# A change to a kernel

A Trainium2 kernel in Tile for eight cores. Each change is traced through the code before it is run; then its result is given, and at the end why.

## The reference

~~~python
import numpy as np
import jax
import jax.numpy as jnp
def _softmax(x, axis=-1):
    return jax.nn.softmax(x, axis=axis)
def _gelu(x):
    return jax.nn.gelu(x, approximate=True)
def _silu(x):
    return jax.nn.silu(x)
def _sigmoid(x):
    return jax.nn.sigmoid(x)
def _layernorm(x, axis=-1, eps=1e-05):
    m = jnp.mean(x, axis=axis, keepdims=True)
    v = jnp.var(x, axis=axis, keepdims=True)
    return (x - m) / jnp.sqrt(v + eps)
def _scatter_add(tgt, idx, src, axis=0):
    return tgt.at[idx].add(src)
def _segment_sum(src, seg, n):
    return jax.ops.segment_sum(src, seg, n)
kernel_name = 'mk_adj_resnorm_d1_adj_r2_cd0312'
def setup_float32(seed: int=0):
    np.random.seed(seed)
    _w = jnp.asarray
    def _rec_inputs():
        import jax
        import jax.numpy as jnp
        _gk = jax.random.key(0)
        x = -0.000929 + 1 * jax.random.normal(jax.random.fold_in(_gk, 1), (2048, 256), jnp.float32)
        _a = jax.random.bernoulli(jax.random.fold_in(_gk, 2), 0.00390625, (2048, 2048))
        _af = _a.astype(jnp.float32)
        _af = _af * jax.random.uniform(jax.random.fold_in(_gk, 3), (2048, 2048), jnp.float32, 0.05, 5.22011)
        adj = _af
        return (x, adj)
    x, adj = _rec_inputs()
    def _L0_gnn_setup():
        import jax, jax.numpy as jnp
        import numpy as np
        N = 1024
        HID = 256
        H = 8
        key = jax.random.key(0)
        ks = jax.random.split(key, 8)
        x = jax.random.normal(ks[0], (N, HID), dtype=jnp.float32)
        sp = jax.random.normal(ks[1], (N, N), dtype=jnp.float32)
        zero_mask = jax.random.uniform(ks[2], (N, N)) < 0.2
        spatial_encoding = jnp.where(zero_mask, 0.0, sp)
        edge_encoding = jax.random.normal(ks[3], (N, N), dtype=jnp.float32)
        s = 1.0 / np.sqrt(HID)
        Wq = jax.random.normal(ks[4], (HID, HID * H), dtype=jnp.float32) * s
        Wk = jax.random.normal(ks[5], (HID, HID * H), dtype=jnp.float32) * s
        Wv = jax.random.normal(ks[6], (HID, HID * H), dtype=jnp.float32) * s
        Wout = jax.random.normal(ks[7], (HID * H, HID), dtype=jnp.float32) * (1.0 / np.sqrt(HID * H))
        return {'x': x, 'spatial_encoding': spatial_encoding, 'edge_encoding': edge_encoding, 'Wq': Wq, 'Wk': Wk, 'Wv': Wv, 'Wout': Wout}
    _L0_gnn_all = _L0_gnn_setup()
    _L0_gnn_in = {k: v for k, v in _L0_gnn_all.items() if k in ('Wq', 'Wk', 'Wv', 'Wout')}
    del _L0_gnn_all
    return {'x': x, 'adj': adj, 'L0_gnn_Wq': _L0_gnn_in['Wq'], 'L0_gnn_Wk': _L0_gnn_in['Wk'], 'L0_gnn_Wv': _L0_gnn_in['Wv'], 'L0_gnn_Wout': _L0_gnn_in['Wout']}
def reference_float32(x, adj, L0_gnn_Wq, L0_gnn_Wk, L0_gnn_Wv, L0_gnn_Wout):
    import jax
    import jax.numpy as jnp
    def _L0_gnn_ref(x, spatial_encoding, edge_encoding, Wq, Wk, Wv, Wout):
        import jax, jax.numpy as jnp
        import numpy as np
        N = 1024
        HID = 256
        H = 8
        n, d = x.shape
        h = Wq.shape[1] // d
        scale = d ** (-0.5)
        q = (x @ Wq).reshape(h, n, d)
        k = (x @ Wk).reshape(h, n, d)
        v = (x @ Wv).reshape(h, n, d)
        a = jnp.einsum('hnd,hmd->hnm', q, k) * scale
        a = a + spatial_encoding + edge_encoding
        mask = spatial_encoding == 0.0
        a = jnp.where(mask, -1000000.0, a)
        a = jax.nn.softmax(a, axis=-1)
        a = jnp.where(mask, 0.0, a)
        out = jnp.einsum('hnm,hmd->hnd', a, v)
        out = out.transpose(1, 0, 2).reshape(n, h * d)
        return out @ Wout
    x = _layernorm(x + _L0_gnn_ref(x, adj, adj, L0_gnn_Wq, L0_gnn_Wk, L0_gnn_Wv, L0_gnn_Wout), axis=-1)
    return x
_drawn_inputs = setup_float32
def setup_float32(seed=0):
    import zlib
    import numpy as np
    out = dict(_drawn_inputs(seed))
    spreads = {}
    factors = {}
    for name, (base, spread) in spreads.items():
        noise = np.random.default_rng([zlib.crc32(name.encode()), seed]).standard_normal(out[name].shape)
        drawn = base * np.exp(spread * noise) if base else spread * noise
        out[name] = jnp.asarray(drawn.astype(out[name].dtype))
    for name, factor in factors.items():
        out[name] = (out[name] * factor).astype(out[name].dtype)
    return out
def setup_inputs():
    return {k: jnp.asarray(v).astype(jnp.bfloat16) for k, v in setup_float32(0).items()}
def reference(**inputs):
    out = reference_float32(**{k: v.astype(jnp.float32) for k, v in inputs.items()})
    return jax.tree.map(lambda v: v.astype(jnp.bfloat16), out)
~~~

## The kernel

This version passes the check below.

~~~python
from contextlib import ExitStack
import concourse.bass as bass
from concourse import mybir
from concourse.masks import make_identity
CORES = ("core_a", "core_b", "hbm")
BF = mybir.dt.bfloat16
F32 = mybir.dt.float32
ALU = mybir.AluOpType
ACTF = mybir.ActivationFunctionType
AX = mybir.AxisListType
PE = mybir.EngineType.PE
DVE = mybir.EngineType.DVE
ACT = mybir.EngineType.Activation
SP = mybir.EngineType.SP
POOL = mybir.EngineType.Pool
SAFE = 34.0
def input_shard_spec():
    return {
        "x": (CORES, None),
    }
def kernel(tc, ins, outs):
    nc = tc.nc
    x, adj = ins["x"], ins["adj"]
    wq, wk, wv, wout = (ins["L0_gnn_W" + n] for n in ("q", "k", "v", "out"))
    out = outs[0]
    BLOCKS = [(0, 0, 4), (1, 0, 4), (2, 0, 4), (3, 0, 3), (3, 3, 1)]
    NB = 4
    with ExitStack() as st:
        const = st.enter_context(tc.sbuf_pool(name="const", bufs=1))
        work = st.enter_context(tc.sbuf_pool(name="work", bufs=2))
        ps = st.enter_context(tc.psum_pool(name="ps", bufs=4))
        pacc = st.enter_context(tc.psum_pool(name="pacc", bufs=1))
        early_stack = ExitStack()
        early = early_stack.enter_context(tc.sbuf_pool(name="early", bufs=1))
        dram = st.enter_context(tc.tile_pool(name="dram", bufs=1, space=bass.MemoryType.DRAM))
        xd = dram.tile([2048, 256], BF, name="xd")
        st.enter_context(tc.manual_schedule(engines={PE, ACT, DVE, SP, POOL}))
        nc.scalar.preload_act_table_set("natural_log_exp_and_others")
        ident = const.tile([128, 128], BF, name="ident")
        make_identity(nc, ident[:])
        xs = early.tile([128, 2, 256], BF, name="xs")
        nc.sync.dma_start(out=xs[:], in_=x.rearrange("(h p) k -> p h k", p=128))
        W = {n: early.tile([128, 2, 2048], BF, name="w" + n) for n in "kqv"}
        wdram = {"k": wk, "q": wq, "v": wv}
        def load_w(n, half, lo=0, hi=1024):
            cols = slice(half * 1024 + lo, half * 1024 + hi)
            nc.sync.dma_start(out=W[n][:, :, cols], in_=wdram[n].rearrange("(h p) c -> p h c", p=128)[:, :, cols])
        adjt = [pool.tile([128, 2048], BF, name=f"adj{t}") for t, pool in enumerate((early, const))]
        def load_adj(t):
            rows = adj[bass.ds(pid * 256 + t * 128, 128), :]
            if t == 0:
                nc.sync.dma_start(out=adjt[0][:], in_=rows)
            else:
                rows = rows.rearrange("(b s q) m -> s b q m", b=2, s=4)
                for s in range(4):
                    nc.sync.dma_start(out=adjt[1][32 * s : 32 * s + 32, :], in_=rows[s])
        load_w("k", 0, 0, 256)
        load_w("k", 0, 256, 1024)
        load_w("k", 1)
        load_w("q", 0)
        pid = nc.sync.partition_id()
        load_w("q", 1)
        load_adj(0)
        load_w("v", 0, 0, 512)
        load_w("v", 0, 512, 1024)
        load_w("v", 1)
        wo = early.tile([128, 2, 256], BF, name="wo")
        nc.sync.dma_start(out=wo[:], in_=wout[bass.ds(pid * 256, 256), :].rearrange("(h p) k -> p h k", p=128))
        load_adj(1)
        xl = const.tile([64, 3, 256], BF, name="xl")
        nc.sync.dma_start(out=xl[:], in_=x[0:192, :].rearrange("(b w) k -> w b k", w=64))
        x64 = const.tile([128, 256], BF, name="x64")
        xsend = const.tile([128, 4, 256], BF, name="xsend")
        zw = early.tile([128, 512], BF, name="zw")
        nc.gpsimd.memset(zw[:], 0.0)
        eps = const.tile([128, 1], F32, name="eps")
        nc.vector.memset(eps[:], 1e-5)
        warm = ps.tile([128, 512], F32, name="warm", tag="s")
        for _ in range(2):
            nc.tensor.matmul(warm[:], zw[:, 0:128], zw[:], start=True, stop=True)
        sel = const.tile([128, 3, 128], BF, name="sel")
        nc.gpsimd.memset(sel[:], 0.0)
        s16 = early.tile([128, 16], BF, name="s16")
        with nc.allow_low_precision(reason="exact 0/1"):
            nc.vector.tensor_reduce(
                out=s16[:], in_=ident[:].rearrange("k (R p) -> k p R", p=16), axis=AX.X, op=ALU.add
            )
        for s in range(3):
            nc.gpsimd.tensor_copy(sel[:, s, 16 * s : 16 * s + 16], s16[:])
        nc.gpsimd.memset(x64[:], 0.0)
        nc.sync.dma_start(out=x64[0:64], in_=x[192:256, :])
        nc.sync.dma_start(out=xsend[64:128], in_=x.rearrange("(t p) k -> p t k", p=64))
        xT = [const.tile([128, 256], BF, name=f"xT{kc}") for kc in range(2)]
        for kc in range(2):
            pt = ps.tile([128, 256], BF, name="pt", tag="s")
            for h in range(2):
                nc.tensor.transpose(pt[:, h * 128 : h * 128 + 128], xs[:, h, kc * 128 : kc * 128 + 128], ident[:])
            if kc == 1:
                nc.scalar.copy(xT[kc][:], pt[:])
            else:
                nc.vector.tensor_copy(xT[kc][:], pt[:])
        wsend = const.tile([128, 2, 16, 64], BF, name="wsend")
        wsend1 = const.tile([128, 4, 512], BF, name="wsend1")
        every = const.tile([128, 2, 8, 16, 64], BF, name="every")
        every1 = const.tile([128, 8, 4, 16, 2, 16], BF, name="every1")
        precv = const.tile([64, 3, 8, 256], BF, name="precv")
        precv3 = const.tile([128, 3, 256], BF, name="precv3")
        precv4 = const.tile([128, 256], BF, name="precv4")
        ylast = const.tile([16, 8, 256], BF, name="ylast")
        yx = const.tile([128, 32, 256], BF, name="yx")
        yall = yx[0:64].rearrange("p (b R) k -> p b R k", b=NB)
        xall = yx[64:128].rearrange("p (R t) k -> p R (t k)", R=8)
        QT = const.tile([128, 2, 16, 8, 16], BF, name="QT")
        KT = const.tile([128, 2, 8, 256], BF, name="KT")
        VT = early.tile([128, 2, 8, 256], BF, name="VT")
        V = const.tile([128, 16, 257], BF, name="V")
        nc.gpsimd.memset(V[:, :, 256:257], 1.0)
        wn, nms = {}, {}
        def gate_dve(t):
            tt = const.tile([128, 2048], BF, name="tt")
            nc.vector.tensor_scalar(tt[:], adjt[t][:], 0.0, -1.0e30, ALU.is_equal, ALU.mult)
            yield
            nc.vector.tensor_tensor(adjt[t][:], tt[:], adjt[t][:], ALU.add)
            yield
            m1 = tt
            nc.vector.tensor_tensor(m1[:, 0:1024], adjt[t][:, 0:1024], adjt[t][:, 1024:2048], ALU.max)
            nc.vector.tensor_tensor(m1[:, 0:512], m1[:, 0:512], m1[:, 512:1024], ALU.max)
            yield
            nc.vector.tensor_tensor(m1[:, 0:256], m1[:, 0:256], m1[:, 256:512], ALU.max)
            mx = work.tile([128, 1], F32, name="mx")
            nc.vector.tensor_reduce(out=mx[:], in_=m1[:, 0:256], axis=AX.X, op=ALU.max)
            nm = nms[t] = work.tile([128, 1], F32, name="nm")
            nc.vector.tensor_scalar(nm[:], mx[:], -5.0e5, -2.0, ALU.max, ALU.mult)
            yield
        def gate_exp(t, g, lo=0, hi=4):
            if (g, lo) == (0, 0):
                wn[t] = [work.tile([128, 4, 256], BF, name=f"wn{i}") for i in range(2)]
            nc.scalar.activation(
                out=wn[t][g][:, lo:hi], in_=adjt[t][:].rearrange("n (r j) -> n j r", j=8)[:, 4 * g + lo : 4 * g + hi, :],
                func=ACTF.Exp, bias=nms[t][:], scale=2.0,
            )
        def gate_transpose_pe():
            pt = ps.tile([128, 8, 128], BF, name="ptw", tag="s")
            for c in range(8):
                nc.tensor.transpose(pt[:, c, :], wn[0][0][:, c // 2, (c % 2) * 128 : (c % 2) * 128 + 128], ident[:])
            nc.scalar.copy(
                wsend[:, :, 0:8, :].rearrange("p b c w -> p c b w"), pt[:].rearrange("p c (b w) -> p c b w", b=2)
            )
        def transpose32(dst, src):
            nc.vector.transpose(
                dst.rearrange("p u c n -> p c u n"), src.rearrange("n j (h u m) -> n (j h) u m", h=2, u=4)
            )
        def gate_transpose_dve():
            w0 = early.tile([128, 4, 8, 32], BF, name="w0")
            for i in range(2):
                transpose32(w0[:, :, 4 * i : 4 * i + 4, :], wn[0][1][:, 2 * i : 2 * i + 2])
            for d in range(4):
                for n in range(4):
                    u = (n + d) % 4
                    nc.gpsimd.tensor_copy(
                        wsend[32 * u : 32 * u + 32, n // 2, 8:16, 32 * (n % 2) : 32 * (n % 2) + 32],
                        w0[32 * n : 32 * n + 32, u],
                    )
        banks = {"n": 0}
        def bank(shape):
            banks["n"] += 1
            if banks["n"] % 2:
                return ps.tile(shape, F32, name="pp", tag="s")
            return pacc.tile(shape, F32, name="pa", tag=f"acc{banks['n'] // 2 % 4}")
        def project(n, j, on_act):
            if n == "q":
                for dc in range(2):
                    pp = bank([128, 256])
                    for kc in range(2):
                        nc.tensor.matmul(
                            pp[:], W[n][:, kc, j * 256 + dc * 128 : j * 256 + dc * 128 + 128], xT[kc][:],
                            start=(kc == 0), stop=(kc == 1),
                        )
                    dst = QT[:, dc].rearrange("d B R (l j) -> d R B l j", j=8)[:, :, :, :, j]
                    src = pp[:].rearrange("d (R B l) -> d R B l", R=8, B=16)
                    if dc == 0 or on_act:
                        nc.scalar.copy(dst, src)
                    else:
                        nc.vector.tensor_copy(dst, src)
                return
            if (n, j) == ("k", 0):
                pps = [bank([128, 256]) for _ in range(2)]
                for kc in range(2):
                    for dc in range(2):
                        nc.tensor.matmul(
                            pps[dc][:], W[n][:, kc, dc * 128 : dc * 128 + 128], xT[kc][:],
                            start=(kc == 0), stop=(kc == 1),
                        )
                nc.scalar.copy(KT[:, 0, 0, :], pps[0][:])
                nc.vector.tensor_copy(KT[:, 1, 0, :], pps[1][:])
                return
            pp = bank([128, 2, 256])
            for dc in range(2):
                for kc in range(2):
                    nc.tensor.matmul(
                        pp[:, dc, :], W[n][:, kc, j * 256 + dc * 128 : j * 256 + dc * 128 + 128], xT[kc][:],
                        start=(kc == 0), stop=(kc == 1),
                    )
            dst = (KT if n == "k" else VT)[:, :, j, :]
            if on_act:
                nc.scalar.copy(dst, pp[:])
            else:
                nc.vector.tensor_copy(dst, pp[:])
        ssq = {"k": W["k"], "q": W["q"]}
        norms = {n: const.tile([128, 2048], BF, name="norm" + n) for n in "kq"}
        sums = const.tile([128, 64], F32, name="sums")
        tops = const.tile([32, 64], F32, name="tops")
        top = const.tile([32, 2], F32, name="top")
        tops_all = const.tile([32, 8, 2], F32, name="tops_all")
        nc.gpsimd.memset(tops[:], 0.0)
        def square(n, dc, eng):
            v = KT[:, dc].rearrange("d j r -> d (j r)") if n == "k" else QT[:, dc].rearrange("d B R q -> d (B R q)")
            eng.tensor_tensor(ssq[n][:, dc], v, v, ALU.mult)
        def add_squares(n, eng):
            eng.tensor_tensor(norms[n][:], ssq[n][:, 0], ssq[n][:, 1], ALU.add)
        def longest(i, n, pool):
            for c in range(4):
                tr = pool.tile([128, 512], BF, name="tr")
                nc.vector.transpose(tr[:], norms[n][:, 512 * c : 512 * c + 512])
                yield
                nc.vector.tensor_reduce(
                    out=sums[:, 16 * c : 16 * c + 16], in_=tr[:].rearrange("p (c i) -> p c i", i=32), axis=AX.X, op=ALU.add
                )
                yield
            for u in range(1, 4):
                nc.vector.tensor_tensor(sums[0:32], sums[0:32], sums[32 * u : 32 * u + 32], ALU.add)
            nc.vector.tensor_reduce(out=tops[:, 32 * i : 32 * i + 1], in_=sums[0:32], axis=AX.X, op=ALU.max)
            yield
        def project_v2(mp, on_act):
            pp = bank([128, 2, 256])
            for h in range(2):
                for dc in range(2):
                    nc.tensor.matmul(
                        pp[:, h, :], VT[:, dc, mp, h * 128 : h * 128 + 128], wo[:, dc, :],
                        start=(dc == 0), stop=(dc == 1),
                    )
            if on_act:
                nc.scalar.copy(V[:, 2 * mp : 2 * mp + 2, 0:256], pp[:])
            else:
                nc.vector.tensor_copy(V[:, 2 * mp : 2 * mp + 2, 0:256], pp[:])
        with tc.collective(
            replica_groups=[list(range(8))], shared_outs=[every[:], every1[:], precv[:], precv3[:], yx[:], precv4[:], ylast[:], tops_all[:]], sems=16
        ) as cc:
            sems = list(cc.sems)
            def send(out_ap, in_ap, acquire, **kw):
                sem = sems.pop(0)
                inc = cc.remote_dma_broadcast_einops(out_ap, in_ap, remote_sem=sem, **kw)
                cc.wait_inc(sem, inc, acquire=[acquire])
            def gather_w(*parts):
                sem, inc, acquire = sems.pop(0), 0, []
                for b, mcs in parts:
                    dst = every[:, b, :, mcs, :]
                    inc += cc.remote_dma_broadcast_einops(
                        dst.rearrange("p R c n -> p R (c n)"), wsend[:, b, mcs, :].rearrange("p c n -> p (c n)"),
                        remote_sem=sem, repeat="R p e -> S p R e",
                    )
                    acquire.append(dst)
                cc.wait_inc(sem, inc, acquire=acquire)
            def guard():
                yield from longest(0, "k", work)
                yield from longest(1, "q", work)
                tt = work.tile([32, 64], F32, name="topst")
                nc.vector.transpose(tt[:], tops[:])
                nc.vector.tensor_reduce(out=top[:], in_=tt[:].rearrange("p (i c) -> p i c", i=2), axis=AX.X, op=ALU.max)
                send(tops_all[:], top[:], tops_all[:], repeat="R p f -> S p R f")
                send(xall, xsend[64:128].rearrange("p t k -> p (t k)"), xall, repeat="R p f -> S p R f")
                yield
            def safe_flag():
                pr = work.tile([32, 8], F32, name="pr")
                nc.vector.tensor_tensor(pr[:], tops_all[:, :, 0], tops_all[:, :, 1], ALU.mult)
                worst = work.tile([32, 1], F32, name="worst")
                nc.vector.tensor_reduce(out=worst[:], in_=pr[:], axis=AX.X, op=ALU.max)
                ok = work.tile([32, 1], mybir.dt.int32, name="ok")
                nc.vector.tensor_scalar(ok[:], worst[:], SAFE * SAFE * 256.0, None, ALU.is_le)
                return ok
            def recompute():
                wbuf = every[:].rearrange("p b R c n -> p (b R c n)")
                wview = {}
                for i, (n, w) in enumerate((("q", wq), ("k", wk), ("v", wv))):
                    wview[n] = wbuf[:, 4096 * i : 4096 * i + 4096].rearrange("p (h c) -> p h c", h=2)
                    nc.scalar.dma_start(out=wview[n], in_=w.rearrange("(h p) c -> p h c", p=128))
                wo_all = wbuf[:, 12288:16384].rearrange("p (g e) -> p g e", g=16)
                nc.scalar.dma_start(out=wo_all, in_=wout.rearrange("(g p) e -> p g e", p=128))
                nc.scalar.dma_start(
                    out=xd.rearrange("(R t p) k -> p (R t) k", R=8, t=4), in_=yx[64:128]
                )
                vt = every1[:].rearrange("p R s c b q -> p (R s c b q)")[:, 0:4096].rearrange("p (c j r) -> p c j r", c=2, j=8)
                with tc.sbuf_pool(name="slow", bufs=1) as slow:
                    yacc = slow.tile([128, 16, 256], F32, name="yacc")
                    nc.vector.memset(yacc[:], 0.0)
                    with tc.For_i(0, 8, 1) as h:
                        xh = slow.tile([128, 2, 256], BF, name="xh")
                        nc.scalar.dma_start(
                            out=xh[:], in_=xd.rearrange("(R h p) k -> R p h k", R=8, h=2)[bass.ds(h, 1)]
                        )
                        xt = slow.tile([128, 2, 256], BF, name="xt")
                        for kc in range(2):
                            pt = ps.tile([128, 256], BF, name="xpt", tag="s")
                            for i in range(2):
                                nc.tensor.transpose(
                                    pt[:, 128 * i : 128 * i + 128], xh[:, i, 128 * kc : 128 * kc + 128], ident[:]
                                )
                            nc.vector.tensor_copy(xt[:, kc], pt[:])
                        with tc.For_i(0, 8, 1) as j:
                            for n in "qkv":
                                for dc in range(2):
                                    pp = ps.tile([128, 256], F32, name="spp", tag="s")
                                    for kc in range(2):
                                        nc.tensor.matmul(
                                            pp[:], wview[n][:, kc, bass.ds(j * 256 + dc * 128, 128)], xt[:, kc],
                                            start=(kc == 0), stop=(kc == 1),
                                        )
                                    if n == "q":
                                        nc.vector.tensor_copy(
                                            QT[:, dc].rearrange("d B R (l j) -> d R B l j", j=8)[:, :, :, :, bass.ds(j, 1)],
                                            pp[:].rearrange("d (R B l o) -> d R B l o", R=8, B=16, o=1),
                                        )
                                    else:
                                        nc.vector.tensor_copy(
                                            (KT[:] if n == "k" else vt)[:, dc, bass.ds(j, 1), :],
                                            pp[:].rearrange("d (o r) -> d o r", o=1),
                                        )
                        with tc.For_i(0, 16, 1) as mc:
                            pp = ps.tile([128, 256], F32, name="spp2", tag="s")
                            for dc in range(2):
                                nc.tensor.matmul(
                                    pp[:], vt[:, dc].rearrange("d j r -> d (j r)")[:, bass.ds(mc * 128, 128)],
                                    wo_all[:, bass.ds(h * 2 + dc, 1)].rearrange("d o e -> d (o e)"),
                                    start=(dc == 0), stop=(dc == 1),
                                )
                            nc.vector.tensor_copy(
                                V[:, bass.ds(mc, 1), 0:256], pp[:].rearrange("m (o e) -> m o e", o=1)
                            )
                        with tc.For_i(0, 16, 1) as B:
                            at = slow.tile([128, 2048], BF, name="at")
                            nc.scalar.dma_start(
                                out=at[:], in_=adj.rearrange("(R B q) m -> B R q m", R=8, B=16)[bass.ds(B, 1)]
                            )
                            atj = at[:].rearrange("n (r j) -> n j r", j=8)
                            a = slow.tile([128, 8, 256], F32, name="a")
                            with tc.For_i(0, 4, 1) as g:
                                sp = ps.tile([128, 2, 256], F32, name="ssp", tag="s")
                                for dc in range(2):
                                    nc.tensor.matmul(
                                        sp[:], QT[:, dc, bass.ds(B, 1)].rearrange("d o R q -> d (o R q)"),
                                        KT[:, dc, bass.ds(g * 2, 2), :], start=(dc == 0), stop=(dc == 1),
                                    )
                                nc.vector.tensor_scalar(a[:, bass.ds(g * 2, 2), :], sp[:], 1.0 / 16.0, None, ALU.mult)
                            nc.vector.scalar_tensor_tensor(a[:], atj, 2.0, a[:], ALU.mult, ALU.add)
                            mk = slow.tile([128, 8, 256], BF, name="mk")
                            nc.vector.tensor_scalar(mk[:], atj, 0.0, None, ALU.not_equal)
                            nc.vector.tensor_tensor(a[:], a[:], mk[:], ALU.mult)
                            nc.vector.tensor_scalar(mk[:], atj, 0.0, -1.0e6, ALU.is_equal, ALU.mult)
                            nc.vector.tensor_tensor(a[:], a[:], mk[:], ALU.add)
                            am = slow.tile([128, 1], F32, name="am")
                            nc.vector.tensor_reduce(out=am[:], in_=a[:], axis=AX.XY, op=ALU.max, negate=True)
                            nc.scalar.activation(out=a[:], in_=a[:], func=ACTF.Exp, bias=am[:], scale=1.0)
                            nc.vector.tensor_scalar(mk[:], atj, 0.0, None, ALU.not_equal)
                            nc.vector.tensor_tensor(
                                at[:], a[:].rearrange("n j r -> n (j r)"), mk[:].rearrange("n j r -> n (j r)"), ALU.mult
                            )
                            gt = slow.tile([128, 16, 128], BF, name="gt")
                            with tc.For_i(0, 16, 1) as mc:
                                pt = ps.tile([128, 128], BF, name="spt", tag="s")
                                nc.tensor.transpose(pt[:], at[:, bass.ds(mc * 128, 128)], ident[:])
                                nc.vector.tensor_copy(gt[:, bass.ds(mc, 1)], pt[:].rearrange("m (o n) -> m o n", o=1))
                            acc = ps.tile([128, 257], F32, name="sacc", tag="s")
                            for mc in range(16):
                                nc.tensor.matmul(acc[:], gt[:, mc], V[:, mc, :], start=(mc == 0), stop=(mc == 15))
                            rr = slow.tile([128, 1], F32, name="srr")
                            nc.vector.tensor_scalar(rr[:], acc[:, 256:257], 1e-30, None, ALU.max)
                            nc.vector.reciprocal(rr[:], rr[:])
                            yb = yacc[:, bass.ds(B, 1)].rearrange("n o e -> n (o e)")
                            nc.vector.scalar_tensor_tensor(yb, acc[:, 0:256], rr[:], yb, ALU.mult, ALU.add)
                    with tc.For_i(0, 16, 1) as B:
                        xr = slow.tile([128, 256], BF, name="xr")
                        nc.scalar.dma_start(out=xr[:], in_=xd.rearrange("(R B q) k -> B R q k", R=8, B=16)[bass.ds(B, 1)])
                        y = slow.tile([128, 256], F32, name="ys")
                        nc.vector.tensor_tensor(y[:], yacc[:, bass.ds(B, 1)].rearrange("n o e -> n (o e)"), xr[:], ALU.add)
                        o = slow.tile([128, 256], BF, name="os")
                        for _ in layernorm(y[:], 128, o[:]):
                            pass
                        nc.scalar.dma_start(out=out.rearrange("(R B q) k -> B R q k", R=8, B=16)[bass.ds(B, 1)], in_=o[:])
            def statistics(y, rows):
                stt = work.tile([128, 6], F32, name="stt")
                nc.vector.bn_stats(stt[0:rows], y)
                mv = work.tile([128, 2], F32, name="mv")
                nc.vector.bn_aggr(mv[0:rows], stt[0:rows])
                return mv
            def inverse_root(mv, rows):
                ri = work.tile([128, 1], F32, name="ri")
                nc.scalar.activation(out=ri[0:rows], in_=mv[0:rows, 1:2], func=ACTF.Ln, bias=eps[0:rows], scale=1.0)
                nc.scalar.activation(out=ri[0:rows], in_=ri[0:rows], func=ACTF.Exp, scale=-0.5)
                return ri
            def layernorm(y, rows, dst):
                mv = statistics(y, rows)
                yield
                ri = inverse_root(mv, rows)
                yield
                nc.vector.tensor_scalar(dst, y, mv[0:rows, 0:1], ri[0:rows], ALU.subtract, ALU.mult)
            for j in range(8):
                project("k", j, j % 2 == 0)
            square("k", 1, nc.gpsimd)
            for j in range(2):
                project("q", j, False)
            square("k", 0, nc.vector)
            for _ in gate_dve(0):
                pass
            for j in range(2, 8):
                project("q", j, True)
            square("q", 1, nc.gpsimd)
            for j in range(8):
                project("v", j, j < 4)
                if j == 3:
                    gate_exp(0, 0)
                    gate_exp(0, 1)
            square("q", 0, nc.vector)
            add_squares("k", nc.gpsimd)
            g1 = gate_dve(1)
            for mp in range(8):
                project_v2(mp, mp != 1)
                if mp == 1:
                    gate_transpose_pe()
                    gather_w((0, slice(0, 8)))
                    add_squares("q", nc.vector)
                if mp == 2:
                    gate_transpose_dve()
                    gather_w((0, slice(8, 16)))
                    gather_w((1, slice(0, 16)))
            early_stack.close()
            late_stack = st.enter_context(ExitStack())
            loop = late_stack.enter_context(tc.sbuf_pool(name="loop", bufs=6, reuse_waits="tile"))
            late = late_stack.enter_context(tc.sbuf_pool(name="late", bufs=1, reuse_waits="tile"))
            psend = late.tile([128, 15, 256], BF, name="psend")
            plast = late.tile([128, 256], BF, name="plast")
            ysend = late.tile([64, NB, 256], BF, name="ysend")
            items = []
            for bi, (b, s0, ns) in enumerate(BLOCKS):
                per = 512 // (128 * ns) if ns in (1, 2, 4) else 1
                for m0 in range(0, 16, per):
                    items.append((bi, list(range(m0, m0 + per))))
            es, ptiles, accs = {}, {}, {}
            def scores(k):
                bi, mcs = items[k]
                b, s0, ns = BLOCKS[bi]
                n = 128 * ns
                sp = ps.tile([128, len(mcs), n], F32, name="sp", tag="s")
                for i, mc in enumerate(mcs):
                    for dc in range(2):
                        nc.tensor.matmul(
                            sp[:, i, :], KT[:, dc, mc // 2, (mc % 2) * 128 : (mc % 2) * 128 + 128],
                            QT[:, dc, 4 * b + s0 : 4 * b + s0 + ns].rearrange("d B R q -> d (B R q)"),
                            start=(dc == 0), stop=(dc == 1),
                        )
                e = es[k] = loop.tile([128, len(mcs), n], BF, name="e")
                nc.scalar.activation(out=e[:], in_=sp[:], func=ACTF.Exp, scale=1.0 / 16.0)
            def gate(k):
                bi, mcs = items[k]
                b, s0, ns = BLOCKS[bi]
                e = es.pop(k)
                p = ptiles[k] = loop.tile([128, len(mcs), ns, 8, 16], BF, name="p")
                if ns > 1:
                    for i, mc in enumerate(mcs):
                        if b < 2:
                            w = every[:, b, :, mc, 16 * s0 : 16 * (s0 + ns)].rearrange("m R (s q) -> m s R q", s=ns)
                        else:
                            w = every1[:, :, s0 : s0 + ns, mc, b - 2, :].rearrange("m R s q -> m s R q")
                        nc.vector.tensor_tensor(
                            p[:, i], e[:, i].rearrange("m (s R q) -> m s R q", s=ns, R=8), w, ALU.mult,
                        )
                else:
                    nc.vector.tensor_tensor(
                        p[:, :, 0], e[:].rearrange("m c (R q) -> m c R q", R=8),
                        every1[:, :, s0, mcs[0] : mcs[-1] + 1, b - 2, :].rearrange("m R c q -> m c R q"), ALU.mult,
                    )
            def attend(k, lo=0, prev=()):
                bi, mcs = items[k]
                b, s0, ns = BLOCKS[bi]
                cols = slice(0, 257) if bi < 4 else slice(128 - lo, 257 - 129 * (lo // 128))
                p = ptiles[k]
                if mcs[0] == 0:
                    for s in range(ns):
                        if lo == 0:
                            accs[bi, s, lo] = pacc.tile([128, cols.stop - cols.start], F32, name=f"acc{s0 + s}")
                        else:
                            accs[bi, s, lo] = ps.tile([128, cols.stop - cols.start], F32, name="accb", tag="s")
                todo = [(mc, i, s, p) for i, mc in enumerate(mcs) for s in range(ns)]
                todo += [(mc, i, s, ptiles[l]) for l in prev for i, mc in enumerate(items[l][1]) for s in range(ns)]
                if prev:
                    todo.sort(key=lambda t: (t[2], t[0]))
                for mc, i, s, pk in todo:
                    nc.tensor.matmul(
                        accs[bi, s, lo][:], pk[:, i, s].rearrange("m R q -> m (R q)"), V[:, mc, cols],
                        start=(mc == 0), stop=(mc == 15),
                    )
            rlast = late.tile([128, 1], F32, name="rlast")
            def finish_last(lo):
                acc = accs[4, 0, lo]
                cols = slice(128 - lo, 256 - lo)
                if lo == 0:
                    nc.vector.tensor_scalar(rlast[:], acc[:, 128:129], 1e-30, None, ALU.max)
                    nc.vector.reciprocal(rlast[:], rlast[:])
                    nc.vector.tensor_scalar(plast[:, cols], acc[:, 0:128], rlast[:], None, ALU.mult)
                else:
                    nc.scalar.activation(out=plast[:, cols], in_=acc[:], func=ACTF.Copy, scale=rlast[:])
                    send(precv4[:], plast[:], precv4[:], rearrange="R (S p) e -> S (R p) e")
            def finish(bi):
                b, s0, ns = BLOCKS[bi]
                B0 = 4 * b + s0
                rr = work.tile([128, 4], F32, name="rr")
                def denom(i):
                    nc.vector.tensor_scalar(rr[:, i : i + 1], accs[bi, i, 0][:, 256:257], 1e-30, None, ALU.max)
                def inverse(i, e):
                    nc.vector.reciprocal(rr[:, i:e], rr[:, i:e])
                def evict(i, on_act):
                    dst, src = psend[:, B0 + i, :], accs[bi, i, 0][:, 0:256]
                    if on_act:
                        nc.scalar.activation(out=dst, in_=src, func=ACTF.Copy, scale=rr[:, i : i + 1])
                    else:
                        nc.vector.tensor_scalar(dst, src, rr[:, i : i + 1], None, ALU.mult)
                denom(0)
                denom(1)
                inverse(0, 2)
                evict(1, True)
                denom(2)
                if bi < 2:
                    denom(3)
                    inverse(2, 4)
                    evict(2, True)
                    evict(0, False)
                else:
                    inverse(2, 3)
                    evict(2, bi == 2)
                    evict(0, False)
                if bi == 2:
                    denom(3)
                    inverse(3, 4)
                if bi < 3:
                    evict(3, False)
                if bi < 3:
                    send(
                        precv[:, bi], psend[:, B0 : B0 + ns], precv[:, bi], rearrange="R (S p) s d -> S (s p) R d",
                    )
                else:
                    send(
                        precv3[:].rearrange("p s d -> p (s d)"),
                        psend[:, B0 : B0 + ns].rearrange("p s d -> p (s d)"),
                        precv3[:], rearrange="R (S p) e -> S (R p) e",
                    )
            def own_rows():
                ys = {}
                def add(b, c):
                    if c == 0:
                        ys[b] = work.tile([64, 256], F32, name="y")
                    cs = slice(64 * c, 64 * c + 64)
                    nc.vector.tensor_reduce(
                        out=ys[b][:, cs], in_=precv[:, b, :, cs].rearrange("w R d -> w d R"), axis=AX.X, op=ALU.add
                    )
                add(0, 0)
                yield
                for b in range(3):
                    for c in range(1, 4):
                        add(b, c)
                        yield
                    nc.vector.tensor_tensor(ys[b][:], ys[b][:], xl[:, b, :], ALU.add)
                    norm = layernorm(ys[b][:], 64, ysend[0:64, b, :])
                    next(norm)
                    yield
                    next(norm)
                    if b < 2:
                        add(b + 1, 0)
                    yield
                    next(norm, None)
                    send(
                        yall[:, b], ysend[:, b, :], yall[:, b], repeat="R p f -> S p R f",
                    )
                    nc.sync.dma_start(
                        out=out.rearrange("(R b w) d -> b w R d", R=8, b=NB)[b], in_=yall[:, b]
                    )
                    yield
            last_of, first_of = {}, {}
            for k, (bi, _) in enumerate(items):
                first_of.setdefault(bi, k)
                last_of[bi] = k
            ahead = {"s": 0, "g": 0}
            def scores_to(k):
                while ahead["s"] < min(k, len(items) - 1) + 1:
                    scores(ahead["s"])
                    ahead["s"] += 1
            def gates_to(k):
                while ahead["g"] < min(k, len(items) - 1) + 1:
                    gate(ahead["g"])
                    ahead["g"] += 1
            side = own_rows()
            scores_to(0)
            next(g1)
            next(g1)
            scores_to(5)
            def second_tile():
                yield from g1
                wt = late.tile([128, 4, 16, 32], BF, name="wt")
                for step in range(5):
                    if step < 4:
                        gate_exp(1, step // 2, 2 * (step % 2), 2 * (step % 2) + 2)
                    if step >= 1:
                        g, i = (step - 1) // 2, (step - 1) % 2
                        transpose32(wt[:, :, 8 * g + 4 * i : 8 * g + 4 * i + 4, :], wn[1][g][:, 2 * i : 2 * i + 2])
                    if step < 4:
                        yield
                def quadrant(u, s):
                    return wsend1[32 * u : 32 * u + 32, s], wt[32 * s : 32 * s + 32, u].rearrange("m c n -> m (c n)")
                for d in range(4):
                    for s in range(4):
                        (nc.vector if d % 2 else nc.gpsimd).tensor_copy(*quadrant((s + d) % 4, s))
                        if d % 2 and s % 2:
                            yield
                send(
                    every1[:].rearrange("p R s c b q -> p R (s c b q)"), wsend1[:].rearrange("p s e -> p (s e)"),
                    every1[:], repeat="R p e -> S p R e",
                )
            tile1 = second_tile()
            lengths = guard()
            for k in range(len(items)):
                bi = items[k][0]
                boundary = 0 < bi < 4 and k == first_of[bi]
                if k >= 1:
                    next(tile1, None)
                scores_to(k + 4 if boundary or k == last_of[3] - 2 else min(k + 3, last_of[3] + 2) if k <= last_of[3] else k + 3)
                if k != last_of[bi]:
                    gates_to(k + 3)
                if first_of[1] < k < last_of[1] - 2 or first_of[2] + 1 < k < last_of[2] - 2:
                    next(lengths, None)
                if k == last_of[3] - 4:
                    ok = safe_flag()
                if k == last_of[3]:
                    gates_to(k + 2)
                    attend(k, prev=(k - 1,))
                elif bi < 3 and k == last_of[bi]:
                    attend(k, prev=(k - 1,))
                elif not (bi < 4 and k == last_of[bi] - 1) and bi < 4:
                    attend(k)
                if k == last_of[bi] and bi < 4:
                    finish(bi)
                if 2 <= bi < 4 and 2 <= k - first_of[bi] and k < last_of[bi] - 2:
                    next(side, None)
            for i, lo in ((0, 0), (1, 0), (0, 128), (1, 128), (2, 0), (3, 0), (2, 128), (3, 128)):
                attend(first_of[4] + i, lo)
            finish_last(0)
            finish_last(128)
            ysl = late.tile([16, 256], BF, name="ysl")
            outv = out.rearrange("(R b w) d -> b w R d", R=8, b=NB)[3]
            tails = [
                (48, 0, [(sel[:, i, :], precv3[:, i, :]) for i in range(3)], ysend[0:48, 3, :], yall[0:48, 3],
                 outv[0:48]),
                (16, 48, [(sel[:, 0, 0:80], precv4[:])], ysl[:], ylast[:], outv[48:64]),
            ]
            rs = []
            for _ in tails:
                rs.append(ps.tile([128, 256], F32, name="rs", tag="s"))
            for i, (rows, first, parts, dst, recv, _) in enumerate(tails):
                nc.tensor.matmul(rs[i][0 : 128 - first], ident[:, first:128], x64[:], start=True, stop=False)
                for n, (w, part) in enumerate(parts):
                    nc.tensor.matmul(rs[i][0 : 128 - first], w, part, start=False, stop=(n == len(parts) - 1))
                mv = statistics(rs[i][0:rows], rows)
                yc = late.tile([64, 256], F32, name=f"yc{i}")
                nc.vector.tensor_scalar(yc[0:rows], rs[i][0:rows], mv[0:rows, 0:1], None, ALU.subtract)
                ri = inverse_root(mv, rows)
                nact = 256 if i == 0 else 80
                nc.scalar.activation(out=dst[:, 0:nact], in_=yc[0:rows, 0:nact], func=ACTF.Copy, scale=ri[0:rows])
                if nact < 256:
                    nc.vector.tensor_scalar(dst[:, nact:256], yc[0:rows, nact:256], ri[0:rows], None, ALU.mult)
                send(recv, dst, recv, repeat="R p f -> S p R f")
            for _, _, _, _, recv, o in tails:
                nc.sync.dma_start(out=o, in_=recv)
            late_stack.close()
            safe = nc.values_load(ok[0:1], min_val=0, max_val=1)
            with tc.If(safe == 0):
                recompute()
~~~

## The check

Each version is built for the chip and then run in the instruction-level simulator with its race detector on. The run must end, and the outputs must be finite and agree with the reference within bounds. A version can fail by a data race, a semaphore race, a deadlock, NaN or inf, wrong values, a read of memory that it has not written, or a refusal by the build. The simulator fills memory that was never written with NaN and refuses most reads of bytes that still belong to an earlier tile. Tile gives a tile its slot at its first write; tiles of one tag take their slots in the order in which the code first writes them, while other ready work may be reordered; a deadlock over slots is found when the kernel is built.

## Change 1, to the kernel above

~~~diff
--- before.py
+++ after.py
@@ -553,27 +553,19 @@
                         precv3[:], rearrange="R (S p) e -> S (R p) e",
                     )
             def own_rows():
-                ys = {}
-                def add(b, c):
-                    if c == 0:
-                        ys[b] = work.tile([64, 256], F32, name="y")
-                    cs = slice(64 * c, 64 * c + 64)
-                    nc.vector.tensor_reduce(
-                        out=ys[b][:, cs], in_=precv[:, b, :, cs].rearrange("w R d -> w d R"), axis=AX.X, op=ALU.add
-                    )
-                add(0, 0)
-                yield
                 for b in range(3):
-                    for c in range(1, 4):
-                        add(b, c)
+                    h4 = late.tile([64, 4, 256], F32, name="h4")
+                    y = work.tile([64, 256], F32, name="y")
+                    nc.gpsimd.tensor_tensor(h4[:], precv[:, b, 0:4], precv[:, b, 4:8], ALU.add)
+                    nc.gpsimd.tensor_tensor(h4[:, 0:2], h4[:, 0:2], h4[:, 2:4], ALU.add)
+                    nc.gpsimd.tensor_tensor(y[:], h4[:, 0], h4[:, 1], ALU.add)
+                    nc.gpsimd.tensor_tensor(y[:], y[:], xl[:, b, :], ALU.add)
+                    for _ in range(6):
                         yield
-                    nc.vector.tensor_tensor(ys[b][:], ys[b][:], xl[:, b, :], ALU.add)
-                    norm = layernorm(ys[b][:], 64, ysend[0:64, b, :])
+                    norm = layernorm(y[:], 64, ysend[0:64, b, :])
                     next(norm)
                     yield
                     next(norm)
-                    if b < 2:
-                        add(b + 1, 0)
                     yield
                     next(norm, None)
                     send(
~~~

### Trace

1. The diff has one hunk, in `own_rows`.
 - Removed: `ys`, `add(b, c)`, the leading `add(0, 0)` with its `yield`, the three-trip loop `for c in range(1, 4)` with a yield each, the VectorE add of `xl`, and `add(b + 1, 0)`.
 - Added tiles: `h4` in `late` (bufs=1, [64, 4, 256] F32, 4096 bytes per partition). `y` is still a `work` tile with tag `y`, bufs=2.
 - Added instructions: four `nc.gpsimd.tensor_tensor` adds per `b`, which read `precv[:, b]` and `xl[:, b, :]`.
 - Added pacing: `for _ in range(6): yield`.
 - No PSUM bank is touched, and no semaphore is named in the changed lines.

2. Legality of the Pool adds. Inputs are `precv[:, b, 0:4]` and `precv[:, b, 4:8]`, each [64, 4, 256] BF in SBUF at partition 0, with output `h4[:]` F32 of the same shape. The second add is [64, 2, 256] in place over `h4[:, 0:2]`. The third gives [64, 256] into `y`. The fourth adds `xl[:, b, :]`, [64, 256], loaded from rows 0..191 as `w b k`. No operand is in PSUM, so the Trainium skill's ban on GpSimd in PSUM is not met. All outputs are F32, so no low-precision accumulation arises. The sum of eight ranks plus `xl` is the same arithmetic as before, apart from order.

3. Could the four chained Pool adds race each other? Each runs over partitions 0..63 and reads partition p only for output partition p. Core k therefore reads only what core k wrote, and the cross-core staleness that the GPSIMD page warns of needs a different core's partitions. Moreover, `h4` and `y` are tracked tiles, so Tile places the waits, including the one from Pool's last `y` write to VectorE's `nc.vector.bn_stats(stt[0:rows], y)`.

4. Space. `late` holds psend 7680, plast 512, ysend 2048, rlast 32, wt 4096, ysl 512 and two yc of 1024, which is 16928 bytes; with `h4` it is 21024. `loop` is 6 × (1024 + 1024) = 12288. Together they take 33312. They stand where `early` stood after `early_stack.close()`, and `early` alone had three W tiles (24576), VT 8192, adj0 4096, w0 2048, xs, wo and zw 1024 each, and s16: about 42016. The growth fits in room the kernel already used.

5. Does `h4` with one slot deadlock? Its writers and readers are all on Pool in program order, so trip `b`+1's first write follows trip `b`'s last read. For `y`, the third tile needs the first released. The first's last reader is the `tensor_scalar` run by `next(norm, None)` in trip 0, and that code precedes trip 2. Neither slot chain closes a cycle.

6. Can Pool block on an unsent `precv`? `precv[:, 0]` is sent in `finish(0)` and `precv[:, 1]` in `finish(1)`, both before block 2's first `next(side, None)`. `precv[:, 2]` is sent in `finish(2)`; whether trip 2 comes after that depends on the yield count, which is needed anyway.

7. Count the calls. `next(side, None)` runs only under `if 2 <= bi < 4 and 2 <= k - first_of[bi] and k < last_of[bi] - 2`. Block 2 has ns=4, so per = 512 // 512 = 1 and 16 items. Block 3 has ns=3, so per = 1 and 16 items. In each, last = first + 15, so `k - first` runs from 2 to 12: 11 calls. The two blocks give 22 calls in all.

8. Count the yields. Before: one after `add(0, 0)`, then per `b` three in the `c` loop, two around `norm` and one after the store, making 1 + 3 × 6 = 19. Twenty-two calls covered 19 with three to spare. After: six in the new loop, two around `norm`, one after the store, making 9 per trip and 27 in all. The yields inside `layernorm` go to `norm` and do not count here.

9. Run the trips. Calls 1 to 6 stop in trip 0's waiting loop; call 7 runs `statistics`, call 8 `inverse_root`, call 9 the final `tensor_scalar`, the send of `yall[:, 0]` and the store to `out`. Call 10, at block 2's offset 11, issues trip 1's Pool adds; call 18, at block 3's offset 8, issues its send and store. Call 19, at block 3's offset 9, issues trip 2's adds, after `finish(2)`, which closes step 6. Calls 20, 21 and 22 reach yields 20, 21 and 22, the fourth of six in trip 2. Call 22 is the last one, at offset 12.

10. Is `side` drained anywhere else? After the item loop come the `attend` calls for block 4, `finish_last(0)`, `finish_last(128)`, and `tails`. None of these names `side`. Its other mention is the creation, `side = own_rows()`. Dropping a suspended generator runs none of the code after its yield here. So for `b = 2` neither the layernorm nor `send(yall[:, b], ...)` nor `nc.sync.dma_start(out=out.rearrange(...)[b], in_=yall[:, b])` is ever traced, on any core.

11. Does something else write those rows? The `out` view is `(R b w)` with 64 rows for each `R` and `b`. The tails store only `b = 3`, as `outv[0:48]` and `outv[48:64]`. `recompute()` would write every row, but only under `tc.If(safe == 0)`. The passing version does not settle which branch these inputs take, since both would be correct there. The flag compares the product of largest squared lengths with 34² × 256 = 295936. With normal rows of 256 entries, a projected row has squared length near 256 and maxima perhaps near 450; 450 × 450 = 202500 lies below the limit. The fast branch is the likely one.

12. What does the omission look like? 512 rows of `out`, 64 for each of 8 values of R, have no writer. Nothing on chip reads `yall[:, 2]`: the tails use `yall[0:48, 3]` and `ylast`, and `recompute` reads `yx[64:128]`. No instruction reads unwritten bytes. The missing send also has no matching wait, because `wait_inc` sits in the same `send`, so no core waits for it. One of the 16 semaphores stays unused; the printed lines show no objection to that.

13. Weighing. The Pool arithmetic, slots, space and arrival order hold. The fault is the pacing: 27 yields against 22 calls, certain on every schedule if the fast branch is taken. The run should end normally with 512 output rows still at the simulator's NaN fill. The forecast is NaN in the output. The main doubt is the guard's branch, since a slow-path recompute would hide the loss.

Verdict before the run: it produces NaN or inf (chance of passing: 4 in 100).

### Result

The version gave wrong values.

~~~text
AssertionError: relative error 4.999996e-01 > 2e-2
assert 0.4999996380262879 < 0.02
~~~

## Trying a fix

Step 10 found it: `side` is never finished, so the 512 rows of `b = 2` are not stored. They are a quarter of 2048 normalized rows; left likely at zero, they give sqrt(1/4) = 0.5, the 4.999996e-01 reported. `range(6)` must shrink until 22 calls suffice.

~~~diff
--- before.py
+++ after.py
@@ -561,5 +561,5 @@
                     nc.gpsimd.tensor_tensor(y[:], h4[:, 0], h4[:, 1], ALU.add)
                     nc.gpsimd.tensor_tensor(y[:], y[:], xl[:, b, :], ALU.add)
-                    for _ in range(6):
+                    for _ in range(4):
                         yield
                     norm = layernorm(y[:], 64, ysend[0:64, b, :])
~~~

Each trip now has 4 + 2 + 1 = 7 yields, 21 in all against 22 calls; `range(5)` would need 24. Call 15, at block 3's offset 5, issues trip 2's Pool adds after `finish(2)`, and call 21 issues its send and store. That send takes the sixteenth of 16 semaphores. Slots and bytes stay unchanged. The small risk is a fault in trip 2 that trips 0 and 1, which have the same form, did not show. Chance of passing: 94 in 100.

The patched version passed the check.

The passing run confirms that `range(4)` cures the fault and keeps the Pool adds; the patched version was not run on a chip. It gives up two waiting yields per trip between the adds and `statistics`. The sentence "`range(6)` must shrink until 22 calls suffice" is too strict: running `side` to its end after the item loop would also issue the missing send and store, but that was not tried. The forecast's "That send takes the sixteenth of 16 semaphores" is false of the order: that send pops the twelfth, and `finish(3)`, `finish_last(128)` and the two tails follow, which makes sixteen in all.

## Why change 1 failed

The deciding rule comes from the code: a suspended generator runs only as far as it is called, and nothing drains `side` after the item loop. Before the change 19 yields stood against 22 calls, so three spare calls protected the last store. A chip would be harmed too, since the failing program lacks those stores. What those rows would hold on a chip was not tested.

The trace in hindsight. Steps 7 to 11 hold on recounting. Step 13 went wrong: "512 output rows still at the simulator's NaN fill". It assumed that the stated NaN fill of unwritten memory also covers the kernel's output tensor `out`. The result is finite, so that fill did not show in the output.

As step 12 notes, no instruction reads `yall[:, 2]` or those rows of `out`, so nothing would trip earlier. The omission is thus only a question of what an unstored output row holds, and neither the code nor the check's text says that about `out` itself. Wrong values deserved weight beside NaN.

Step 11's estimate of the flag fits the result: `recompute()` would have written every row. The space sum in step 4 recounts to the same bytes.

To carry over. When a change alters the yields of a generator stepped by a guarded loop, count the calls that loop makes against the step holding the last store, and look for a drain after it. An output row with no store may show as finite wrong values and not as NaN.
